# A change to a kernel

A Trainium2 kernel in raw Bass. Each change is traced through the code before it is run; then its result is given, and at the end why.

## The kernel

This version passes the check below. Parts that the changes do not touch are left out, as marked.

~~~python
import concourse.bass as bass
# ... lines 2 to 9 stand in the diff
    B, T, E = out.shape
    TT = T // P
    NT = B * TT
    GP = 16
    C0, C1, C2 = (a.shape[1] // B for a in (x0, x1, x2))
    T1, T2 = idx1.shape[0] // GP, idx2.shape[0] // GP
    EM = w0t.shape[1]
# ... lines 17 to 23 stand in the diff
    TOPK = 2
    NTILE = TOPK * NT + NE - 1
    ROW = E + 2
    ID, GATE = E, E + 1
    EPS = 1e-5
# ... lines 29 to 34 stand in the diff
        def sb(name, shape, dt=fp32):
            return ctx.enter_context(nc.sbuf_tensor(name, shape, dt))
        def ps(name, shape):
            return ctx.enter_context(nc.psum_tensor(name, shape, fp32))
# ... lines 39 to 61 stand in the diff
        lng_b = sb("lng_b", [P, E])
# ... lines 63 to 70 stand in the diff
            def part(shape, dt=fp32):
# ... lines 72 to 77 stand in the diff
                if dt != fp32:
                    a = a.bitcast(dt)
                names = "abcd"[:len(shape) - 1]
                if len(shape) == 2:
                    return a
# ... lines 83 to 98 stand in the diff
        st1 = sb("st1", [P, TT, 6])
        mv1 = sb("mv1", [P, TT, 2])
        rs1 = sb("rs1", [P, TT])
# ... lines 102 to 113 stand in the diff
        onT = sb("onT", [KH, 2 * T])
# ... lines 115 to 132 left out
        iota = sb("iota", [P, NTILE])
# ... lines 134 to 164 left out
        BK = ps("BK", [P, 8, 512])
        S, ST, M0, M1 = BK[:, 0:HU, :], BK[:, HU:2 * HU, :], BK[:, 6, :], BK[:, 7, :]
        H = [BK[:, 2 * p:2 * p + 2, :].rearrange("p b n -> p (b n)")[:, 0:FF] for p in range(2)]
# ... lines 168 to 195 stand in the diff
        def moe_loads(sp):
            sp.wait_ge(s["r_tab"], 1)
            sp.wait_ge(s["sc2"], 16 * NT)
            sp.wait_ge(s["sc1"], 16 * NT)
# ... lines 200 to 288 left out
        def moe_vector(dve):
            done = [0]
# ... lines 291 to 378 left out
        def moe_gpsimd(pool):
# ... lines 380 to 382 left out
            pool.wait_ge(s["pool_r"], B)
# ... lines 384 to 386 left out
            pool.wait_ge(s["r_gate2"], 1)
# ... lines 388 to 394 stand in the diff
                pool.wait_ge(s["m_y"], t + 1)
                pool.wait_ge(s[f"m_meta{p}"], 16 * k + 16)
                wait_prev(pool, s["m_add"], 16 * t)
                nc.gpsimd.tensor_tensor(yg8[p][:, :], ysum[p][:, :], meta[p][:, 1:2].to_broadcast([P, E]),
                                        ALU.mult).then_inc(s["m_yg"], 1)
# ... lines 400 to 410 left out
            with pool.Fori(1, NTILE // 2) as k:
                add(2 * k, k, 0)
                add(2 * k + 1, k, 1)
            add(NTILE - 1, NTILE // 2, 0, more=False)
# ... lines 415 to 430 stand in the diff
                (lnb_b[:, :], ln_b.partition_broadcast(P)),
            ]
# ... lines 433 to 466 stand in the diff
                last.then_inc(s["pe_xT"], 1)
# ... lines 468 to 474 stand in the diff
                    last = nc.tensor.matmul(M0[0:T2, EM:2 * EM], x12T[:, at + c * T2:at + (c + 1) * T2],
# ... lines 476 to 486 stand in the diff
                for c in range(TT):
                    o = M0[:, c * E:(c + 1) * E]
                    nc.tensor.matmul(o, y01[:, c * P:(c + 1) * P], wfa[:, :], start=True, stop=False)
                    last = nc.tensor.matmul(o, y2[:, c * P:(c + 1) * P], wfb[:, :], start=False, stop=True)
                last.then_inc(s["pe_h"], 1)
            def f_x1T(n):
                pe.wait_ge(s["dve_x1"], n + 1)
                for c in range(2):
                    for t in range(TT):
# ... lines 496 to 552 stand in the diff
                    pe.wait_ge(s["dve_v"], i + 1)
                pe.wait_ge(s["act_exp"], U * i + u + 1)
# ... lines 555 to 560 left out
            def b_oT(j, t):
                if t == 0:
                    pe.wait_ge(s["act_oT"], U * j + U)
                else:
                    pe.wait_ge(s["dve_on"], TT * j + t)
                for u in range(U):
                    last = transpose(M1[:, u * HU * 32:(u + 1) * HU * 32], oT[:, u, t * P:(t + 1) * P], HU * 32)
                last.then_inc(s["pe_oT"], 1)
            def b_onT(j):
                pe.wait_ge(s["dve_on"], TT * j + TT)
                for c in range(2):
                    for t in range(TT):
                        f = on[:, t, :, :].rearrange("p h d -> p (h d)")
                        last = transpose(M1[0:KH, (c * TT + t) * P:(c * TT + t + 1) * P],
                                         f[:, c * KH:(c + 1) * KH], P)
                last.then_inc(s["pe_onT"], 1)
            def b_y(j):
# ... lines 578 to 584 left out
            def b_x2T(j):
                pe.wait_ge(s["dve_x2"], j + 1)
                for c in range(2):
                    for t in range(TT):
                        last = transpose(M1[0:KH, (c * TT + t) * P:(c * TT + t + 1) * P],
                                         x2c[:, t, c * KH:(c + 1) * KH], P)
                last.then_inc(s["pe_x2T"], 1)
            def b_lg(j):
                pe.wait_ge(s["act_x2T"], j + 1)
# ... lines 594 to 597 left out
                                                start=(c == 0), stop=(c == 1))
# ... lines 599 to 676 stand in the diff
        def _(act):
            act.wait_ge(s["ld_const"], n_const)
# ... lines 679 to 690 stand in the diff
                wait_prev(act, s["pe_h"], n)
                nc.scalar.activation(y01[:, :], M0[:, 0:T], ACT.Identity, bias=bias01[:, :])
                nc.scalar.activation(y2[0:EM, :], M0[0:EM, T:2 * T], ACT.Identity, bias=bias2[:, :]) \
                    .then_inc(s["act_y"], 1)
            def f_x1T(n):
                act.wait_ge(s["pe_x1T"], n + 1)
# ... lines 697 to 714 stand in the diff
                nc.scalar.activation(pT[u % 2][:, :, :], ST[:, :, :], ACT.Exp).then_inc(s["act_exp"], 1)
            def a_oT(i, u):
                act.wait_ge(s["pe_pv"], U * i + u + 1)
                if u == 0:
                    wait_prev(act, s["pe_oT"], TT * i)
                nc.scalar.activation(oT[:, u, :], M1[0:HU * 32, 0:T], ACT.Copy).then_inc(s["act_oT"], 1)
            def b_onT(j):
                act.wait_ge(s["pe_onT"], j + 1)
                wait_prev(act, s["pe_yat"], j)
                nc.scalar.activation(onT[:, :], M1[0:KH, :], ACT.Copy).then_inc(s["act_onT"], 1)
            def b_x2T(j):
                act.wait_ge(s["pe_x2T"], j + 1)
                wait_prev(act, s["pe_lg"], j)
                nc.scalar.activation(x2T[:, :], M1[0:KH, :], ACT.Copy).then_inc(s["act_x2T"], 1)
            def step(i, p, tok, att, clo):
# ... lines 730 to 774 stand in the diff
                last.then_inc(done_st, 1)
                apart(dve)
# ... lines 777 to 785 left out
            def f_h(n):
                dve.wait_ge(s["pe_h"], n + 1)
                dst = hr[:, ds(TT * n, TT), :]
# ... lines 789 to 791 left out
                dve.wait_ge(s["dve_h"], n + 1)
# ... lines 793 to 795 left out
            def f_x1(n):
                dve.wait_ge(s["pool_rs1"], n + 1)
# ... lines 798 to 808 stand in the diff
                nc.vector.tensor_copy(v[p][:, :, :, 0:HD],
                                      M0[:, 0:TT * E].rearrange("p (t h d) -> p t h d", t=TT, d=HD)) \
# ... lines 811 to 827 stand in the diff
                    wait_prev(dve, s["pe_onT"], j)
                m = M1[:, 0:HEADS * 32].rearrange("p (h d) -> p h d", d=32)
                nc.vector.reciprocal(rden[:, t, :], m[:, :, HD]).then_inc(s["dve_rden"], 1)
                dve.wait_ge(s["dve_rden"], TT * j + t + 1)
# ... lines 832 to 834 left out
            def b_yb(j):
# ... lines 836 to 858 left out
            def b_lg(j):
                dve.wait_ge(s["pe_lg"], j + 1)
                nc.vector.tensor_copy(lg[:, ds(TT * j, TT), :], M1[:, 0:TT * NE].rearrange("p (t e) -> p t e", e=NE)) \
# ... lines 862 to 899 stand in the diff
        def _(pool):
# ... lines 901 to 905 left out
                .then_inc(s["pool_init"], 1)
# ... lines 907 to 915 stand in the diff
                                             bass.IndirectOffsetOnAxis(i1[:, g:g + 1], 0)).then_inc(s["ga1"], 16)
            pool.wait_ge(s["ld_idx0"], 16)
            for c in range(TT):
                for g in range(GP):
# ... lines 920 to 930 stand in the diff
                    .then_inc(s["pool_xs"], 1)
            def rsqrt(rs, mv, var, ready, free, added, done, n):
                pool.wait_ge(ready, n + 1)
                wait_prev(pool, free, n)
# ... lines 935 to 944 stand in the diff
                    rsqrt(rs1, mv1, var1, s["dve_mv1"], s["dve_x1"], s["pool_var1"], s["pool_rs1"], n)
                if clo:
                    hj = hr[:, ds(TT * j, TT), :]
                    pool.wait_ge(s["dve_yn"], j + 1)
                    nc.gpsimd.tensor_tensor(yg[:, :, :], yn[:, :, :], lng_b[:, :].unsqueeze(1).to_broadcast([P, TT, E]),
                                            ALU.mult).then_inc(s["pool_ln"], 1)
                    pool.wait_ge(s["pool_ln"], 2 * j + 1)
                    nc.gpsimd.tensor_tensor(yl[:, :, :], yg[:, :, :], lnb_b[:, :].unsqueeze(1).to_broadcast([P, TT, E]),
# ... lines 953 to 960 stand in the diff
            over_images(pool, step)
# ... lines 962 to 973 left out
def kernel(**inputs):
# ... lines 975 to 980 left out
    B, C, H, _ = x.shape
    T, P = 256, 128
# ... lines 983 to 987 left out
    arrays = {
# ... lines 989 to 995 left out
        "ew1": a["L0_ffn_W1"], "eb1": a["L0_ffn_b1"], "ew2": a["L0_ffn_W2"], "eb2": a["L0_ffn_b2"],
# ... lines 997 to 1003 stand in the diff
    nc = bacc.Bacc("TRN2", target_bir_lowering=False, num_devices=1)
# ... lines 1005 to 1010 left out
~~~

## The check

Each version is built for the chip and then run in the instruction-level simulator with its race detector on. The run must end, and the outputs must be finite and agree with the reference within bounds. A version can fail by a data race, a semaphore race, a deadlock, NaN or inf, wrong values, a read of memory that it has not written, or a refusal by the build. The simulator fills memory that was never written with NaN and refuses most reads of bytes that still belong to an earlier tile.

## Change 1, to the kernel above

~~~diff
--- before.py
+++ after.py
@@ -2,8 +2,8 @@
 from concourse import mybir
 from contextlib import ExitStack
 def vit_tower(nc, x0, x1, x2, w0t, w1t, w2t, b012, wft, bf, idx0, idx1, idx2, w_qkv, w_out, b_out, ln_g, ln_b,
-              wrt, ew1, eb1, ew2, eb2, c_ident, c_tri, c_interp1, c_interp2, c_kone, c_iota, out):
-    fp32, i32 = mybir.dt.float32, mybir.dt.int32
+              wrt, ew1, eb1, ew2, eb2, c_ident, c_tri, c_interp1, c_interp2, c_iota, out):
+    fp32, bf16, i32 = mybir.dt.float32, mybir.dt.bfloat16, mybir.dt.int32
     ALU, ACT, AX = mybir.AluOpType, mybir.ActivationFunctionType, mybir.AxisListType
     ds = bass.ds
     P = 128
@@ -17,7 +17,11 @@
     KH = E // 2
     HD, HEADS = 16, E // 16
     U, HU = 4, HEADS // 4
-    G = HEADS // 4
+    HH = HEADS // 2
+    NPART = 3
+    QPART, KPART = (0, 0, 1, 1, 0, 2), (0, 1, 0, 1, 2, 0)
+    KS = len(QPART) * HD
+    KM = KS + NPART
     NX1, NX2 = GP * C1 // KH, GP * C2 // KH
     NE, DM, FF = ew1.shape
     FC = FF // P
@@ -29,6 +33,8 @@
     SCALE = 1.0 / HD ** 0.5
     HILO = 512 // P
     xs_d = nc.dram_tensor("slot_rows", (NTILE * P, ROW), fp32).ap()
+    g2_d = nc.dram_tensor("level2_patches", (idx2.shape[0], x2.shape[1]), fp32).ap()
+    qk_d = nc.dram_tensor("qk_parts", (2, 2, NPART, E, T), bf16).ap()
     acc_d = nc.dram_tensor("acc_rows", (NT * P + P, E), fp32).ap()
     ctx = ExitStack()
     with ctx:
@@ -39,23 +45,22 @@
         def sem(name):
             return ctx.enter_context(nc.semaphore(name))
         ident = sb("ident", [P, P])
+        ident16 = sb("ident16", [P, P], bf16)
         tri = sb("tri", [P, P])
         ones = sb("ones", [P, P])
-        kone = sb("kone", [P, 1])
         mhalf = sb("mhalf", [P, TT])
         epsc = sb("epsc", [P, TT])
-        m1c = sb("m1c", [T1, T])
-        m2c = sb("m2c", [T2, T])
-        w0s = sb("w0s", [GP * C0, EM])
+        bd = sb("bd", [P, P])
+        rr = sb("rr", [P, T])
+        bd2 = sb("bd2", [P, EM])
+        rr2 = sb("rr2", [P, T])
         w1s = sb("w1s", [KH, NX1, EM])
         w2s = sb("w2s", [KH, NX2, EM])
         bias01 = sb("bias01", [P, 1])
         bias2 = sb("bias2", [EM, 1])
         wfa = sb("wfa", [P, E])
         wfb = sb("wfb", [EM + 1, E])
-        wq = sb("wq", [KH, 2, G * P])
-        wk = sb("wk", [KH, 2, G * P])
-        wv = sb("wv", [KH, 2, E])
+        wqkv = sb("wqkv", [KH, 2, 3 * E])
         wo = sb("wo", [KH, 2, E])
         wr = sb("wr", [KH, 2, NE])
         bout_b = sb("bout_b", [P, E])
@@ -63,8 +68,11 @@
         lnb_b = sb("lnb_b", [P, E])
         i0 = sb("i0", [P, TT, GP], i32)
         i1 = sb("i1", [T1, GP], i32)
-        i2 = sb("i2", [T2, GP], i32)
-        n_shared = GP * B * (C2 + C1 + TT * C0)
+        i2 = sb("i2", [P, T2 * GP // P], i32)
+        g1 = sb("g1", [T1, GP, B * C1])
+        g0 = sb("g0", [P, TT, GP, B * C0])
+        g2 = sb("g2", [P, T2 * GP // P, B * C2])
+        n_shared = 17000
         shared = sb("shared", [P, n_shared])
         def carve():
             at = [0]
@@ -72,6 +80,8 @@
                 n = 1
                 for d in shape[1:]:
                     n *= d
+                if dt == bf16:
+                    n //= 2
                 a = shared[0:shape[0], at[0]:at[0] + n]
                 at[0] += n
                 assert at[0] <= n_shared
@@ -83,16 +93,10 @@
                 return a.rearrange(f"p ({' '.join(names)}) -> p {' '.join(names)}",
                                    **dict(zip(names[1:], shape[2:])))
             return part
-        early = carve()
-        g2 = early([T2, GP, B * C2])
-        g1 = early([T1, GP, B * C1])
-        g0 = early([P, TT, GP, B * C0])
         xs0 = sb("xs0", [P, TT, GP, C0])
         xs1 = sb("xs1", [T1, GP, C1])
-        xs2 = sb("xs2", [T2, GP, C2])
-        x0T = sb("x0T", [GP * C0, T])
+        xs2 = [sb(f"xs2{p}", [T2, GP, C2]) for p in range(2)]
         x12T = sb("x12T", [KH, NX1 * T1 + NX2 * T2])
-        o12 = sb("o12", [T1, 2 * EM])
         y01 = sb("y01", [P, T])
         y2 = sb("y2", [EM + 1, T])
         hr = sb("hr", [P, NT, E])
@@ -102,12 +106,17 @@
         var1 = sb("var1", [P, TT])
         xn1 = sb("xn1", [P, TT, E])
         x1T = sb("x1T", [KH, 2, T])
-        qT = [sb(f"qT{p}", [P, G, T]) for p in range(2)]
-        kT = [sb(f"kT{p}", [P, G, T]) for p in range(2)]
+        early = carve()
+        qk = early([KH, 2, NPART, 2, T], bf16)
+        qkr = [early([KH, 2 * T]) for which in range(2)]
+        qs = [early([KM, HEADS, T], bf16) for p in range(2)]
+        ks = [early([KM, HEADS, T], bf16) for p in range(2)]
         v = [sb(f"v{p}", [P, TT, HEADS, 2 * HD]) for p in range(2)]
-        negmax = sb("negmax", [P, TT, HEADS, 32])
-        qa = sb("qa", [P, G, T])
-        pT = [sb(f"pT{p}", [P, HU, 2 * T]) for p in range(2)]
+        negmax = sb("negmax", [P, TT, HEADS])
+        nmr = sb("nmr", [P, 2, TT, HH])
+        nm = sb("nm", [P, 2, TT, NPART, HH], bf16)
+        nmT = sb("nmT", [NPART * HH, 2, T], bf16)
+        pT = [early([P, HU, 2 * T]) for p in range(2)]
         oT = sb("oT", [HU * 32, U, T])
         rden = sb("rden", [P, TT, HEADS])
         on = sb("on", [P, TT, HEADS, HD])
@@ -168,28 +177,35 @@
         XT = [BK[:, 4 + p, :] for p in range(2)]
         Y = [BK[:, 6 + p, 0:E] for p in range(2)]
         names = ("ld_const ld_idx0 ld_idx1 ld_idx2 ga0 ga1 ga2 ld_w dve_init pool_init pool_zero ld_pad pool_xs "
-                 "pe_xT pe_o12 pe_y pe_h pe_x1T pe_q01 pe_q2k0 pe_k12 pe_v pe_s pe_nmT pe_st pe_pv "
-                 "pe_oT pe_onT pe_yat pe_x2T pe_lg act_xT act_o12 act_y act_x1T act_q01 act_q2k0 act_exp "
-                 "act_oT act_onT act_x2T dve_max dve_qa dve_on dve_rden dve_h dve_st1 dve_mv1 dve_x1 dve_k12 dve_v "
+                 "pe_xT pe_o12 pe_y pe_h pe_x1T pe_q pe_k pe_v pe_s pe_nmT pe_st pe_pv "
+                 "pe_oT pe_onT pe_yat pe_x2T pe_lg act_xT act_o12 act_y act_x1T act_q act_k act_nmT act_exp "
+                 "act_oT act_onT act_x2T dve_max dve_nmp dve_nm dve_on dve_rden dve_h dve_st1 dve_mv1 dve_x1 dve_q dve_k dve_q3 dve_k3 pool_q pool_k dve_v "
                  "dve_yb dve_st2 dve_mv2 dve_yn dve_st3 dve_mv3 dve_x2 dve_lg pool_rs1 pool_rs2 pool_rs3 "
-                 "pool_var1 pool_var2 pool_var3 pool_ln pool_h2 pool_r st_acc "
+                 "ld_xs20 ld_xs21 st_g2 st_qk0 st_qk1 ld_qk0 ld_qk1 ld_mx0 ld_mx1 pool_var1 pool_var2 pool_var3 pool_ln pool_h2 pool_r st_acc "
                  "r_dve r_ls r_exp r_cnt pe_rank pe_tot r_slot r_gate1 r_gate2 r_tab sc1 sc2 "
                  "m_x0 m_x1 m_wa0 m_wa1 m_wb0 m_wb1 m_b0 m_b1 m_tr m_xT m_s1 m_gelu m_s2 m_y m_yg m_add m_meta0 m_meta1 out_done").split()
         s = {n: sem(n) for n in names}
-        n_const = 20 * 16
+        N_QK = 16 * 2 * len(QPART)
+        n_const = 16 * 16
         block = ctx.enter_context(nc.Block())
         def over_images(eng, step):
             step(-1, 1, True, False, False)
             step(0, 0, True, True, False)
             step(1, 1, True, True, True)
             step(2, 0, True, True, True)
-            with eng.Fori(1, (B - 2) // 2) as k:
+            with eng.Fori(1, B // 2 - 2) as k:
                 step(2 * k + 1, 1, True, True, True)
                 step(2 * k + 2, 0, True, True, True)
+            step(B - 3, (B - 3) % 2, True, True, True)
+            step(B - 2, (B - 2) % 2, True, True, True)
             step(B - 1, (B - 1) % 2, False, True, True)
             step(B, B % 2, False, False, True)
         def apart(eng):
             eng.wait_ge(s["ld_const"], n_const)
+        def more(n):
+            return not isinstance(n, int) or n + 1 < B
+        def half(i, p):
+            return (i - p) // 2
         def wait_prev(eng, which, count):
             if not (isinstance(count, int) and count <= 0):
                 eng.wait_ge(which, count)
@@ -388,7 +404,7 @@
             for t in range(NT):
                 nc.gpsimd.indirect_dma_start(xs_d, bass.IndirectOffsetOnAxis(slot[1][:, t:t + 1], 0),
                                              xrow[:, t, :], None).then_inc(s["sc2"], 16)
-            pool.wait_ge(s["st_acc"], 16 * B)
+            pool.wait_ge(s["st_acc"], 16)
             def load_meta(t, p):
                 pool.dma_start(meta[p][:, :], xs_d[ds(t * P, P), E:ROW]).then_inc(s[f"m_meta{p}"], 16)
             def add(t, k, p, more=True):
@@ -415,16 +431,15 @@
         @block.sync
         def _(sp):
             sp.dma_start(i0[:, :, :], idx0.rearrange("(c p g) -> p c g", c=TT, g=GP)).then_inc(s["ld_idx0"], 16)
-            sp.dma_start(i2[:, :], idx2.rearrange("(p g) -> p g", g=GP)).then_inc(s["ld_idx2"], 16)
+            sp.dma_start(i2[:, :], idx2.rearrange("(p c) -> p c", p=P)).then_inc(s["ld_idx2"], 16)
             sp.dma_start(i1[:, :], idx1.rearrange("(p g) -> p g", g=GP)).then_inc(s["ld_idx1"], 16)
             consts = [
-                (ident[:, :], c_ident), (tri[:, :], c_tri), (kone[:, :], c_kone), (m1c[:, :], c_interp1),
-                (m2c[:, :], c_interp2), (iota[:, :], c_iota), (w0s[:, :], w0t),
+                (ident[:, :], c_ident), (tri[:, :], c_tri), (iota[:, :], c_iota),
                 (w1s[:, :, :], w1t.rearrange("(c p) e -> p c e", p=KH)),
                 (w2s[:, :, :], w2t.rearrange("(c p) e -> p c e", p=KH)),
                 (bias01[:, :], b012[0:P, :]), (bias2[:, :], b012[P:P + EM, :]),
                 (wfa[:, :], wft[0:P, :]), (wfb[0:EM, :], wft[P:E, :]), (wfb[EM:EM + 1, :], bf),
-                (wv[:, :, :], w_qkv[:, 2 * E:3 * E].rearrange("(c p) n -> p c n", p=KH)),
+                (wqkv[:, :, :], w_qkv.rearrange("(c p) n -> p c n", p=KH)),
                 (wo[:, :, :], w_out.rearrange("(c p) n -> p c n", p=KH)),
                 (wr[:, :, :], wrt.rearrange("(c p) n -> p c n", p=KH)),
                 (bout_b[:, :], b_out.partition_broadcast(P)), (lng_b[:, :], ln_g.partition_broadcast(P)),
@@ -433,34 +448,66 @@
             for dst, src in consts:
                 sp.dma_start(dst, src).then_inc(s["ld_const"], 16)
             sp.wait_ge(s["dve_init"], 1)
-            for dst, at in ((wq, 0), (wk, E)):
-                for c in range(2):
-                    sp.dma_start(dst[:, c, :].rearrange("p (h d) -> p h d", d=32)[:, :, 0:HD],
-                                 w_qkv[c * KH:(c + 1) * KH, at:at + E].rearrange("p (h d) -> p h d", d=HD)) \
-                        .then_inc(s["ld_w"], 16)
+            for dst, src in ((bd[0:GP * C0, 0:EM], w0t), (rr[P - T1:P, :], c_interp1), (rr2[0:T2, :], c_interp2)):
+                sp.dma_start(dst, src).then_inc(s["ld_w"], 16)
             sp.wait_ge(s["pool_init"], 3)
             sp.dma_start(xs_d.rearrange("(t p) n -> p t n", p=P),
                          padrow[:, :].unsqueeze(1).to_broadcast([P, NTILE, ROW])).then_inc(s["ld_pad"], 16)
             sp.dma_start(acc_d[NT * P:NT * P + P, :], padrow[:, 0:E]).then_inc(s["ld_pad"], 16)
-            with sp.Fori(0, B) as j:
-                sp.wait_ge(s["pool_r"], j + 1)
-                sp.dma_start(acc_d[ds(j * T, T), :].rearrange("(t p) e -> p t e", p=P),
-                             hr[:, ds(TT * j, TT), :]).then_inc(s["st_acc"], 16)
+            def a_mx(i, p, v):
+                sp.wait_ge(s["act_nmT"], 2 * i + v + 1)
+                for part in range(NPART):
+                    sp.dma_start(qs[p][KS + part:KS + part + 1, v * HH:(v + 1) * HH, :],
+                                 nmT[part * HH:(part + 1) * HH, v, :]).then_inc(s[f"ld_mx{v}"], 16)
+            def f_qk(n, p, m):
+                apart(sp)
+                sp.wait_ge(s["dve_k3"], n + 1)
+                wait_prev(sp, s["pe_st"], U * (n - 1))
+                sp.dma_start(qk_d[p].rearrange("a b (c r) t -> r a b c t", r=KH), qk[:, :, :, :, :]) \
+                    .then_inc(s[f"st_qk{p}"], 16)
+                sp.wait_ge(s[f"st_qk{p}"], 16 * m + 16)
+                for dst, a, parts in ((qs[p], 0, QPART), (ks[p], 1, KPART)):
+                    for r, b in enumerate(parts):
+                        sp.dma_start(dst[r * HD:(r + 1) * HD, :, :],
+                                     qk_d[p, a, b].rearrange("(h d) t -> d h t", d=HD)) \
+                            .then_inc(s[f"ld_qk{p}"], 16)
+            def f_xs2(n, p):
+                wait_prev(sp, s["pe_xT"], n - 1)
+                sp.dma_start(xs2[p][:, :, :], g2_d.rearrange("(t g) (b c) -> b t g c", g=GP, c=C2)[ds(n, 1)]
+                             .rearrange("a t g c -> (a t) g c")).then_inc(s[f"ld_xs2{p}"], 16)
+            def step(i, p, tok, att, clo):
+                if tok and more(i + 1):
+                    f_xs2(i + 2, p)
+                if att:
+                    a_mx(i, p, 0)
+                    a_mx(i, p, 1)
+                if tok:
+                    f_qk(i + 1, 1 - p, half(i + 1, 1 - p))
+            sp.wait_ge(s["ga2"], 16 * (T2 * GP // P))
+            sp.dma_start(g2_d.rearrange("(p c) n -> p c n", p=P), g2[:, :, :]).then_inc(s["st_g2"], 16)
+            sp.wait_ge(s["st_g2"], 16)
+            f_xs2(0, 0)
+            over_images(sp, step)
+            sp.wait_ge(s["pool_r"], B)
+            sp.dma_start(acc_d[0:NT * P, :].rearrange("(t p) e -> p t e", p=P), hr[:, :, :]).then_inc(s["st_acc"], 16)
             moe_loads(sp)
         @block.tensor
         def _(pe):
             pe.wait_ge(s["ld_const"], n_const)
-            pe.wait_ge(s["ld_w"], 64)
-            pe.wait_ge(s["dve_init"], 2)
+            pe.wait_ge(s["ld_w"], 48)
+            pe.wait_ge(s["dve_init"], 3)
             def transpose(dst, src, n):
                 return nc.tensor.matmul(dst, src, ident[0:n, 0:n], start=True, stop=True, is_transpose=True)
-            def f_xT(n):
+            def f_xT(n, p):
+                if isinstance(n, int) and n == 0:
+                    pe.wait_ge(s["pool_xs"], 1)
+                    pe.wait_ge(s["ld_xs20"], 16)
                 for c in range(TT):
                     transpose(M0[0:GP * C0, c * P:(c + 1) * P], xs0[:, c, :, :].rearrange("p g c -> p (g c)"), P)
                 f = xs1[:, :, :].rearrange("p g c -> p (g c)")
                 for c in range(NX1):
                     transpose(M0[0:KH, T + c * T1:T + (c + 1) * T1], f[:, c * KH:(c + 1) * KH], T1)
-                f = xs2[:, :, :].rearrange("p g c -> p (g c)")
+                f = xs2[p][:, :, :].rearrange("p g c -> p (g c)")
                 at = T + NX1 * T1
                 for c in range(NX2):
                     last = transpose(M0[0:KH, at + c * T2:at + (c + 1) * T2], f[:, c * KH:(c + 1) * KH], T2)
@@ -468,7 +515,7 @@
             def f_o12(n):
                 pe.wait_ge(s["act_xT"], n + 1)
                 for c in range(NX1):
-                    nc.tensor.matmul(M0[0:T1, 0:EM], x12T[:, c * T1:(c + 1) * T1], w1s[:, c, :],
+                    nc.tensor.matmul(M0[P - T1:P, 0:EM], x12T[:, c * T1:(c + 1) * T1], w1s[:, c, :],
                                      start=(c == 0), stop=(c == NX1 - 1))
                 at = NX1 * T1
                 for c in range(NX2):
@@ -476,11 +523,9 @@
                                             w2s[:, c, :], start=(c == 0), stop=(c == NX2 - 1))
                 last.then_inc(s["pe_o12"], 1)
             def f_y(n):
-                apart(pe)
                 pe.wait_ge(s["act_o12"], n + 1)
-                nc.tensor.matmul(M0[0:EM, 0:T], w0s[:, :], x0T[:, :], start=True, stop=True)
-                nc.tensor.matmul(M0[EM:2 * EM, 0:T], o12[:, 0:EM], m1c[:, :], start=True, stop=True)
-                nc.tensor.matmul(M0[0:EM, T:2 * T], o12[0:T2, EM:2 * EM], m2c[:, :], start=True, stop=True) \
+                nc.tensor.matmul(M0[:, 0:T], bd[:, :], rr[:, :], start=True, stop=True)
+                nc.tensor.matmul(M0[0:EM, T:2 * T], bd2[:, :], rr2[:, :], start=True, stop=True) \
                     .then_inc(s["pe_y"], 1)
             def f_h(n):
                 pe.wait_ge(s["act_y"], n + 1)
@@ -496,57 +541,47 @@
                         last = transpose(M0[0:KH, (c * TT + t) * P:(c * TT + t + 1) * P],
                                          xn1[:, t, c * KH:(c + 1) * KH], P)
                 last.then_inc(s["pe_x1T"], 1)
-            def project(dst, w, g):
-                for c in range(2):
-                    last = nc.tensor.matmul(dst, w[:, c, g * P:(g + 1) * P], x1T[:, c, :],
-                                            start=(c == 0), stop=(c == 1))
-                return last
-            def f_q01(n):
-                pe.wait_ge(s["act_x1T"], n + 1)
-                project(M0[:, 0:T], wq, 0)
-                project(M0[:, T:2 * T], wq, 1).then_inc(s["pe_q01"], 1)
-            def f_q2k0(n):
-                pe.wait_ge(s["act_q01"], n + 1)
-                project(M0[:, 0:T], wq, 2)
-                project(M0[:, T:2 * T], wk, 0).then_inc(s["pe_q2k0"], 1)
-            def f_k12(n):
-                pe.wait_ge(s["act_q2k0"], n + 1)
-                project(M0[:, 0:T], wk, 1)
-                project(M0[:, T:2 * T], wk, 2).then_inc(s["pe_k12"], 1)
+            def f_qk(n, which, free, done):
+                pe.wait_ge(free, n + 1)
+                for h in range(2):
+                    at = which * E + h * KH
+                    for c in range(2):
+                        last = nc.tensor.matmul(M0[0:KH, h * T:(h + 1) * T], wqkv[:, c, at:at + KH], x1T[:, c, :],
+                                                start=(c == 0), stop=(c == 1))
+                last.then_inc(done, 1)
             def f_v(n):
-                pe.wait_ge(s["dve_k12"], n + 1)
+                pe.wait_ge(s["dve_k"], n + 1)
                 for t in range(TT):
                     for c in range(2):
                         last = nc.tensor.matmul(M0[:, t * E:(t + 1) * E], x1T[:, c, t * P:(t + 1) * P],
-                                                wv[:, c, :], start=(c == 0), stop=(c == 1))
+                                                wqkv[:, c, 2 * E:3 * E], start=(c == 0), stop=(c == 1))
                 last.then_inc(s["pe_v"], 1)
             def a_s(i, p, u):
                 if u == 0:
-                    pe.wait_ge(s["act_q2k0"], i + 1)
-                    pe.wait_ge(s["dve_k12"], i + 1)
+                    pe.wait_ge(s[f"ld_qk{p}"], N_QK * half(i, p) + N_QK)
                 wait_prev(pe, s["dve_max"], U * i + u)
                 for t in range(TT):
                     for a in range(HU):
-                        g, r = divmod(HU * u + a, 4)
-                        rows = slice(32 * r, 32 * r + 32)
-                        last = nc.tensor.matmul(S[:, a, t * T:(t + 1) * T], qT[p][rows, g, t * P:(t + 1) * P],
-                                                kT[p][rows, g, :], start=True, stop=True)
+                        h = HU * u + a
+                        last = nc.tensor.matmul(S[:, a, t * T:(t + 1) * T], qs[p][0:KS, h, t * P:(t + 1) * P],
+                                                ks[p][0:KS, h, :], start=True, stop=True)
                 last.then_inc(s["pe_s"], 1)
-            def a_nmT(i, g):
-                pe.wait_ge(s["dve_max"], U * i + g + 2)
+            def a_nmT(i, v):
+                pe.wait_ge(s["dve_nm"], 2 * i + v + 1)
                 for t in range(TT):
-                    last = transpose(M1[:, t * P:(t + 1) * P],
-                                     negmax[:, t, 4 * g:4 * g + 4, :].rearrange("p h d -> p (h d)"), P)
+                    last = nc.tensor.matmul(M1[0:NPART * HH, t * P:(t + 1) * P],
+                                            nm[:, v, t, :, :].rearrange("p a h -> p (a h)"), ident16[:, :],
+                                            start=True, stop=True)
                 last.then_inc(s["pe_nmT"], 1)
             def a_st(i, p, u):
-                pe.wait_ge(s["dve_qa"], G * i + min(u + 1, G))
+                if u % 2 == 0:
+                    pe.wait_ge(s[f"ld_mx{u // 2}"], 16 * NPART * (i + 1))
                 wait_prev(pe, s["act_exp"], U * i + u)
                 for t in range(TT):
                     for a in range(HU):
-                        g, r = divmod(HU * u + a, 4)
-                        rows = slice(32 * r, 32 * r + 32)
-                        last = nc.tensor.matmul(ST[:, a, t * T:(t + 1) * T], kT[p][rows, g, t * P:(t + 1) * P],
-                                                qa[rows, g, :], start=True, stop=True)
+                        h = HU * u + a
+                        last = nc.tensor.matmul(ST[:, a, t * T:(t + 1) * T], ks[p][:, h, t * P:(t + 1) * P],
+                                                qs[p][:, h, :], start=True, stop=True)
                 last.then_inc(s["pe_st"], 1)
             def a_pv(i, p, u):
                 if u == 0:
@@ -599,78 +634,75 @@
                 last.then_inc(s["pe_lg"], 1)
             def step(i, p, tok, att, clo):
                 n, j = i + 1, i - 1
+                if tok:
+                    f_xT(n, 1 - p)
+                if clo:
+                    b_oT(j, 0)
                 if att:
                     a_s(i, p, 0)
                 if clo:
-                    b_oT(j, 0)
+                    b_oT(j, 1)
+                if tok:
+                    f_o12(n)
                 if att:
                     a_s(i, p, 1)
                 if clo:
-                    b_oT(j, 1)
+                    b_onT(j)
+                if tok:
+                    f_y(n)
                 if att:
                     if clo:
-                        pe.wait_ge(s["dve_on"], TT * j + TT)
-                    if tok:
-                        pe.wait_ge(s["dve_v"], n)
-                        pe.wait_ge(s["pool_xs"], n + 1)
+                        pe.wait_ge(s["act_onT"], j + 1)
                     a_nmT(i, 0)
-                if tok:
-                    if not att:
-                        pe.wait_ge(s["pool_xs"], n + 1)
-                    f_xT(n)
+                    a_s(i, p, 2)
+                if tok:
+                    f_h(n)
+                if clo:
+                    if att:
+                        pe.wait_ge(s["act_nmT"], 2 * i + 1)
+                    b_y(j)
+                if att:
+                    a_s(i, p, 3)
+                    pe.wait_ge(s["dve_yb"], j + 1) if clo else pe.wait_ge(s["act_nmT"], 2 * i + 1)
+                    a_nmT(i, 1)
+                if tok:
+                    f_x1T(n)
                 if att:
                     a_st(i, p, 0)
-                    a_s(i, p, 2)
-                if tok:
-                    f_o12(n)
+                if tok:
+                    f_qk(n, 0, s["act_x1T"], s["pe_q"])
+                if att:
+                    pe.wait_ge(s["act_nmT"], 2 * i + 2)
+                    a_pv(i, p, 0)
+                    a_st(i, p, 1)
+                if tok:
+                    f_qk(n, 1, s["dve_q"], s["pe_k"])
+                if att:
+                    pe.wait_ge(s["act_oT"], U * i + 1)
+                    a_pv(i, p, 1)
+                    a_st(i, p, 2)
+                if clo:
+                    pe.wait_ge(s["act_oT"], U * i + 2) if att else pe.wait_ge(s["dve_yb"], j + 1)
+                    b_x2T(j)
+                if att:
+                    pe.wait_ge(s["act_x2T"], j + 1) if clo else pe.wait_ge(s["act_oT"], U * i + 2)
+                    a_pv(i, p, 2)
+                    a_st(i, p, 3)
+                if tok:
+                    if more(n):
+                        pe.wait_ge(s[f"ld_xs2{p}"], 16 * half(n + 1, p) + 16)
+                        pe.wait_ge(s["pool_xs"], n + 2)
+                    f_v(n)
                 if clo:
                     if att:
-                        pe.wait_ge(s["dve_qa"], G * i + 1)
-                    b_onT(j)
-                if att:
-                    pe.wait_ge(s["act_onT"], j + 1) if clo else pe.wait_ge(s["dve_qa"], G * i + 1)
-                    a_nmT(i, 1)
-                    a_st(i, p, 1)
-                if tok:
-                    f_y(n)
-                if att:
-                    pe.wait_ge(s["dve_qa"], G * i + 2)
-                    a_pv(i, p, 0)
-                    a_s(i, p, 3)
-                if clo:
-                    if att:
-                        pe.wait_ge(s["act_oT"], U * i + 1)
-                    b_y(j)
-                if tok:
-                    f_h(n)
-                if att:
-                    pe.wait_ge(s["dve_yb"], j + 1) if clo else pe.wait_ge(s["act_oT"], U * i + 1)
-                    a_nmT(i, 2)
-                    a_st(i, p, 2)
-                    pe.wait_ge(s["dve_qa"], G * i + 3)
-                    a_pv(i, p, 1)
-                    a_st(i, p, 3)
-                if tok:
-                    f_x1T(n)
-                if att:
-                    pe.wait_ge(s["act_oT"], U * i + 2)
-                    a_pv(i, p, 2)
-                if tok:
-                    f_q01(n)
-                    f_q2k0(n)
-                if att:
-                    pe.wait_ge(s["act_oT"], U * i + 3)
+                        pe.wait_ge(s["act_oT"], U * i + 3)
+                    b_lg(j)
+                if att:
+                    pe.wait_ge(s["dve_lg"], j + 1) if clo else pe.wait_ge(s["act_oT"], U * i + 3)
                     a_pv(i, p, 3)
                 if tok:
-                    f_k12(n)
-                if clo:
-                    pe.wait_ge(s["act_oT"], U * i + 4) if att else pe.wait_ge(s["dve_yb"], j + 1)
-                    b_x2T(j)
-                    b_lg(j)
-                if tok:
-                    f_v(n)
-                if clo and att:
-                    pe.wait_ge(s["dve_lg"], j + 1)
+                    apart(pe)
+                    pe.wait_ge(s["dve_v"], n + 1)
             over_images(pe, step)
             moe_tensor(pe)
         @block.scalar
@@ -679,12 +711,12 @@
             def f_xT(n):
                 act.wait_ge(s["pe_xT"], n + 1)
                 wait_prev(act, s["pe_y"], n)
-                nc.scalar.activation(x0T[:, :], M0[0:GP * C0, 0:T], ACT.Copy)
+                nc.scalar.activation(rr[0:GP * C0, :], M0[0:GP * C0, 0:T], ACT.Copy)
                 nc.scalar.activation(x12T[:, :], M0[0:KH, T:2 * T], ACT.Copy).then_inc(s["act_xT"], 1)
             def f_o12(n):
                 act.wait_ge(s["pe_o12"], n + 1)
-                nc.scalar.activation(o12[:, 0:EM], M0[0:T1, 0:EM], ACT.Copy)
-                nc.scalar.activation(o12[0:T2, EM:2 * EM], M0[0:T2, EM:2 * EM], ACT.Copy) \
+                nc.scalar.activation(bd[P - T1:P, EM:2 * EM], M0[P - T1:P, 0:EM], ACT.Copy)
+                nc.scalar.activation(bd2[0:T2, :], M0[0:T2, EM:2 * EM], ACT.Copy) \
                     .then_inc(s["act_o12"], 1)
             def f_y(n):
                 act.wait_ge(s["pe_y"], n + 1)
@@ -697,18 +729,15 @@
                 wait_prev(act, s["pe_v"], n)
                 nc.scalar.activation(x1T[:, :, :].rearrange("p c t -> p (c t)"), M0[0:KH, :], ACT.Copy) \
                     .then_inc(s["act_x1T"], 1)
-            def f_q01(n, p):
-                act.wait_ge(s["pe_q01"], n + 1)
-                wait_prev(act, s["pe_s"], U * (n - 1))
-                wait_prev(act, s["pe_st"], U * (n - 1))
-                wait_prev(act, s["dve_qa"], G * (n - 1))
-                nc.scalar.activation(qT[p][:, 0:2, :].rearrange("p g t -> p (g t)"), M0[:, :], ACT.Copy,
-                                     scale=SCALE).then_inc(s["act_q01"], 1)
-            def f_q2k0(n, p):
-                act.wait_ge(s["pe_q2k0"], n + 1)
-                nc.scalar.activation(qT[p][:, 2, :], M0[:, 0:T], ACT.Copy, scale=SCALE)
-                nc.scalar.activation(kT[p][:, 0, :], M0[:, T:2 * T], ACT.Identity, bias=kone[:, :]) \
-                    .then_inc(s["act_q2k0"], 1)
+            def f_qk(n, p, which, scale, ready, done):
+                act.wait_ge(ready, n + 1)
+                if which == 0:
+                    wait_prev(act, s[f"st_qk{1 - p}"], 16 * half(n + 1, 1 - p))
+                nc.scalar.activation(qk[:, which, 0, :, :].rearrange("p h t -> p (h t)"), M0[0:KH, :], ACT.Copy,
+                                     scale=scale).then_inc(done, 1)
+            def a_nmT(i, v):
+                act.wait_ge(s["pe_nmT"], 2 * i + v + 1)
+                nc.scalar.activation(nmT[:, v, :], M1[0:NPART * HH, 0:T], ACT.Copy).then_inc(s["act_nmT"], 1)
             def a_exp(i, u):
                 act.wait_ge(s["pe_st"], U * i + u + 1)
                 wait_prev(act, s["pe_pv"], U * i + u - 1)
@@ -730,45 +759,49 @@
                 n, j = i + 1, i - 1
                 if tok:
                     f_xT(n)
+                    f_o12(n)
+                if clo:
+                    b_onT(j)
+                if tok:
+                    f_y(n)
+                if att:
+                    a_nmT(i, 0)
+                    a_nmT(i, 1)
+                if tok:
+                    f_x1T(n)
                 if att:
                     a_exp(i, 0)
                 if tok:
-                    f_o12(n)
-                if clo:
-                    b_onT(j)
-                if att:
+                    f_qk(n, 1 - p, 0, SCALE, s["pe_q"], s["act_q"])
+                if att:
+                    a_oT(i, 0)
                     a_exp(i, 1)
                 if tok:
-                    f_y(n)
-                if att:
-                    a_oT(i, 0)
+                    f_qk(n, 1 - p, 1, 1.0, s["pe_k"], s["act_k"])
+                if att:
+                    a_oT(i, 1)
                     a_exp(i, 2)
-                    a_oT(i, 1)
+                if clo:
+                    b_x2T(j)
+                if att:
+                    a_oT(i, 2)
                     a_exp(i, 3)
-                if tok:
-                    f_x1T(n)
-                if att:
-                    a_oT(i, 2)
-                if tok:
-                    f_q01(n, 1 - p)
-                    f_q2k0(n, 1 - p)
-                if att:
                     a_oT(i, 3)
-                if clo:
-                    b_x2T(j)
             over_images(act, step)
             moe_scalar(act)
         @block.vector
         def _(dve):
-            nc.vector.memset(wq[:, :, :], 0.0)
-            nc.vector.memset(wk[:, :, :], 0.0).then_inc(s["dve_init"], 1)
+            for a in (bd, rr, bd2):
+                nc.vector.memset(a[:, :], 0.0)
+            nc.vector.memset(rr2[:, :], 0.0).then_inc(s["dve_init"], 1)
             for p in range(2):
                 nc.vector.memset(v[p][:, :, :, :], 1.0)
-            nc.vector.memset(negmax[:, :, :, :], 0.0)
+                nc.vector.memset(ks[p][KS:KM, :, :], 1.0)
             nc.vector.memset(ones[:, :], 1.0)
             nc.vector.memset(y2[EM:EM + 1, :], 1.0).then_inc(s["dve_init"], 1)
             dve.wait_ge(s["dve_init"], 2)
             dve.wait_ge(s["ld_const"], n_const)
+            nc.vector.tensor_copy(ident16[:, :], ident[:, :]).then_inc(s["dve_init"], 1)
             def norm_stats(src, st, mv, done_st, done_mv, n):
                 for t in range(TT):
                     last = nc.vector.bn_stats(st[:, t, :], src(t))
@@ -798,11 +831,16 @@
                 wait_prev(dve, s["pe_x1T"], n)
                 normalize(lambda t: xn1[:, t, :], lambda t: hr[:, ds(TT * n + t, 1), :].rearrange("p a e -> p (a e)"),
                           mv1, rs1).then_inc(s["dve_x1"], 1)
-            def f_k12(n, p):
-                dve.wait_ge(s["pe_k12"], n + 1)
-                wait_prev(dve, s["pe_st"], U * (n - 1))
-                nc.vector.tensor_scalar(kT[p][:, 1:3, :].rearrange("p g t -> p (g t)"), M0[:, :], kone[:, :],
-                                        None, ALU.add).then_inc(s["dve_k12"], 1)
+            def f_qk(n, which, scale, ready, done):
+                dve.wait_ge(ready, n + 1)
+                nc.vector.scalar_tensor_tensor(qkr[which][:, :], M0[0:KH, :], scale,
+                                               qk[:, which, 0, :, :].rearrange("p h t -> p (h t)"),
+                                               ALU.mult, ALU.subtract).then_inc(done, 1)
+            def f_qk3(n, which, ready, done):
+                dve.wait_ge(ready, n + 1)
+                nc.vector.tensor_tensor(qk[:, which, 2, :, :].rearrange("p h t -> p (h t)"), qkr[which][:, :],
+                                        qk[:, which, 1, :, :].rearrange("p h t -> p (h t)"),
+                                        ALU.subtract).then_inc(done, 1)
             def f_v(n, p):
                 dve.wait_ge(s["pe_v"], n + 1)
                 wait_prev(dve, s["pe_pv"], U * (n - 1))
@@ -811,17 +849,21 @@
                     .then_inc(s["dve_v"], 1)
             def a_max(i, u):
                 dve.wait_ge(s["pe_s"], U * i + u + 1)
-                if u == 0:
-                    wait_prev(dve, s["pe_nmT"], G * i)
-                nc.vector.tensor_reduce(negmax[:, :, HU * u:HU * u + HU, HD].rearrange("p t h -> p h t"),
+                nc.vector.tensor_reduce(negmax[:, :, HU * u:HU * u + HU].rearrange("p t h -> p h t"),
                                         S[:, :, :].rearrange("p a (t k) -> p a t k", t=TT), AX.X, ALU.max,
                                         negate=True).then_inc(s["dve_max"], 1)
-            def a_qa(i, p, g):
-                dve.wait_ge(s["pe_nmT"], G * i + g + 1)
-                if g == 0:
-                    wait_prev(dve, s["pe_st"], U * i)
-                nc.vector.tensor_tensor(qa[:, g, :], M1[:, 0:T], qT[p][:, g, :], ALU.add) \
-                    .then_inc(s["dve_qa"], 1)
+            def a_nm(i, v):
+                dve.wait_ge(s["dve_max"], U * i + 2 * v + 2)
+                wait_prev(dve, s["pe_nmT"], 2 * i)
+                m, at = negmax[:, :, v * HH:(v + 1) * HH], NPART * (2 * i + v)
+                nc.vector.tensor_copy(nm[:, v, :, 0, :], m).then_inc(s["dve_nmp"], 1)
+                dve.wait_ge(s["dve_nmp"], at + 1)
+                nc.vector.tensor_tensor(nmr[:, v, :, :], m, nm[:, v, :, 0, :], ALU.subtract).then_inc(s["dve_nmp"], 1)
+                dve.wait_ge(s["dve_nmp"], at + 2)
+                nc.vector.tensor_copy(nm[:, v, :, 1, :], nmr[:, v, :, :]).then_inc(s["dve_nmp"], 1)
+                dve.wait_ge(s["dve_nmp"], at + 3)
+                nc.vector.tensor_tensor(nm[:, v, :, 2, :], nmr[:, v, :, :], nm[:, v, :, 1, :], ALU.subtract) \
+                    .then_inc(s["dve_nm"], 1)
             def b_on(j, t):
                 dve.wait_ge(s["pe_oT"], TT * j + t + 1)
                 if t == 0:
@@ -862,38 +904,41 @@
                     .then_inc(s["dve_lg"], 1)
             def step(i, p, tok, att, clo):
                 n, j = i + 1, i - 1
+                if clo:
+                    b_on(j, 0)
                 if att:
                     a_max(i, 0)
                 if clo:
-                    b_on(j, 0)
+                    b_on(j, 1)
                 if att:
                     a_max(i, 1)
-                if clo:
-                    b_on(j, 1)
-                if att:
-                    a_qa(i, p, 0)
+                    a_nm(i, 0)
                     a_max(i, 2)
-                    a_qa(i, p, 1)
+                if tok:
+                    f_h(n)
+                if clo:
+                    b_yb(j)
+                if att:
                     a_max(i, 3)
-                if clo:
-                    b_yb(j)
-                if tok:
-                    f_h(n)
-                if att:
-                    a_qa(i, p, 2)
+                    a_nm(i, 1)
+                if tok:
+                    f_x1(n)
                 if clo:
                     b_yn(j)
                 if tok:
-                    f_x1(n)
+                    f_qk(n, 0, SCALE, s["act_q"], s["dve_q"])
                 if clo:
                     b_stats(j)
                 if tok:
-                    f_k12(n, 1 - p)
+                    f_qk3(n, 0, s["pool_q"], s["dve_q3"])
+                    f_qk(n, 1, 1.0, s["act_k"], s["dve_k"])
                 if clo:
                     b_x2(j)
+                if tok:
+                    f_qk3(n, 1, s["pool_k"], s["dve_k3"])
+                    f_v(n, 1 - p)
+                if clo:
                     b_lg(j)
-                if tok:
-                    f_v(n, 1 - p)
             over_images(dve, step)
             moe_vector(dve)
         @block.gpsimd
@@ -907,9 +952,9 @@
             nc.gpsimd.iota(xrow[:, :, ID].bitcast(i32), [[P, NT]], base=0, channel_multiplier=1) \
                 .then_inc(s["pool_init"], 1)
             pool.wait_ge(s["ld_idx2"], 16)
-            for g in range(GP):
-                nc.gpsimd.indirect_dma_start(g2[:, g, :], None, x2,
-                                             bass.IndirectOffsetOnAxis(i2[:, g:g + 1], 0)).then_inc(s["ga2"], 16)
+            for c in range(T2 * GP // P):
+                nc.gpsimd.indirect_dma_start(g2[:, c, :], None, x2,
+                                             bass.IndirectOffsetOnAxis(i2[:, c:c + 1], 0)).then_inc(s["ga2"], 16)
             pool.wait_ge(s["ld_idx1"], 16)
             for g in range(GP):
                 nc.gpsimd.indirect_dma_start(g1[:, g, :], None, x1,
@@ -920,11 +965,10 @@
                     nc.gpsimd.indirect_dma_start(g0[:, c, g, :], None, x0,
                                                  bass.IndirectOffsetOnAxis(i0[:, c, g:g + 1], 0)) \
                         .then_inc(s["ga0"], 16)
-            for k, n in (("ga2", GP), ("ga1", GP), ("ga0", TT * GP)):
+            for k, n in (("ga1", GP), ("ga0", TT * GP)):
                 pool.wait_ge(s[k], 16 * n)
             def f_xs(n):
                 wait_prev(pool, s["pe_xT"], n)
-                nc.gpsimd.tensor_copy(xs2[:, :, :], g2[:, :, ds(n * C2, C2)])
                 nc.gpsimd.tensor_copy(xs1[:, :, :], g1[:, :, ds(n * C1, C1)])
                 nc.gpsimd.tensor_copy(xs0[:, :, :, :].rearrange("p t g c -> p (t g) c"),
                                       g0[:, :, :, ds(n * C0, C0)].rearrange("p t g c -> p (t g) c")) \
@@ -935,10 +979,17 @@
                 nc.gpsimd.tensor_tensor(var[:, :], mv[:, :, 1], epsc[:, :], ALU.add).then_inc(added, 1)
                 pool.wait_ge(added, n + 1)
                 nc.gpsimd.tensor_tensor(rs[:, :], var[:, :], mhalf[:, :], ALU.pow).then_inc(done, 1)
+            def f_qk2(n, which, ready, done):
+                apart(pool)
+                pool.wait_ge(ready, n + 1)
+                nc.gpsimd.tensor_copy(qk[:, which, 1, :, :].rearrange("p h t -> p (h t)"), qkr[which][:, :]) \
+                    .then_inc(done, 1)
             def step(i, p, tok, att, clo):
                 n, j = i + 1, i - 1
-                if tok:
-                    f_xs(n)
+                if isinstance(n, int) and n == 0:
+                    f_xs(0)
+                if tok and more(n):
+                    f_xs(n + 1)
                 if clo:
                     rsqrt(rs2, mv2, var2, s["dve_mv2"], s["dve_yn"], s["pool_var2"], s["pool_rs2"], j)
                 if tok:
@@ -953,8 +1004,15 @@
                                             ALU.add).then_inc(s["pool_ln"], 1)
                     pool.wait_ge(s["pool_ln"], 2 * j + 2)
                     nc.gpsimd.tensor_tensor(hj, hj, yl[:, :, :], ALU.add).then_inc(s["pool_h2"], 1)
+                    apart(pool)
                     pool.wait_ge(s["pool_h2"], j + 1)
+                if tok:
+                    f_qk2(n, 0, s["dve_q"], s["pool_q"])
+                if clo:
                     rsqrt(rs3, mv3, var3, s["dve_mv3"], s["dve_x2"], s["pool_var3"], s["pool_rs3"], j)
+                if tok:
+                    f_qk2(n, 1, s["dve_k"], s["pool_k"])
+                if clo:
                     pool.wait_ge(s["dve_x2"], j + 1)
                     nc.gpsimd.tensor_copy(xrow[:, ds(TT * j, TT), 0:E], x2c[:, :, :])
                     nc.gpsimd.tensor_tensor(hj, hj, x2c[:, :, :], ALU.add).then_inc(s["pool_r"], 1)
@@ -997,7 +1055,6 @@
         "c_ident": np.eye(P, dtype=np.float32), "c_tri": np.triu(np.ones((P, P), np.float32), 1),
         "c_interp1": _interpolation(a[k + "idx1"].size // 16, T),
         "c_interp2": _interpolation(a[k + "idx2"].size // 16, T),
-        "c_kone": (np.arange(P) % 32 == 16).astype(np.float32)[:, None],
         "c_iota": np.tile(np.arange(2 * B * T // P + 15, dtype=np.float32), (P, 1)),
     }
     arrays = {n: np.ascontiguousarray(v) for n, v in arrays.items()}
~~~

### Trace

1. Hunk by hunk.
- Signature: `c_kone` goes, `bf16` enters. `G` becomes `HH`; `NPART`, `QPART`, `KPART`, `KS`, `KM` are new. DRAM scratch `g2_d`, `qk_d` is new.
- SBUF: `bd`, `rr`, `bd2`, `rr2`, `wqkv`, `ident16` replace older tiles. `g0`, `g1`, `g2` leave `shared`; `qk`, `qkr`, `qs`, `ks`, `pT` enter it. `xs2` is doubled; `nm`, `nmr`, `nmT` are new.
- Semaphores renamed, `n_const` 16*16, `over_images` peels two more steps, `more` and `half` added.
- SP: new loads, `f_xs2`, `a_mx`, `f_qk`, and one accumulator store, so Pool waits `st_acc` 16.
- PE, Act, DVE and Pool: split-bf16 q/k, max through matmul rows, new step order on M0 and M1.

2. Sizes. `onT [KH, 2*T]` is copied from one bank and T=256. `x12T` must fill T columns. E=192 (KH=96, HEADS=12, HU=3, HH=6) and EM=64 fit `wfb` and `bias01`. KS = 6*16 = 96, KM = 99. The carve uses 1536 + 2*512 + 2*1536 + 2*1536 + 2*1536 = 11776 words, below 17000. Five-dimensional `qk` needs four names, and `"abcd"` has four. Removed `qT`, `kT`, `qa`, `pT`, `wq`, `wk` and the wide `negmax` free more than the added tiles appear to take. The late carve's size is left out.

3. Constants. The list counts ident, tri, iota, w1s, w2s, two biases, wfa, two wfb, wqkv, wo, wr, bout, lng, lnb: 16, equal to `n_const`. `ld_w` gets three DMAs, 48. `dve_init` is raised three times, and PE waits for 3, so the memsets of `ks[p][KS:KM]` (start 96, a legal quadrant) and the `ident16` copy precede every matmul.

4. Are the zero rows of `bd` and `rr` written? DVE clears both, SP waits `dve_init` 1, then fills corners. Act writes `rr[0:GP*C0]` only after `pe_xT`, hence after PE saw 3. Block product: rows 0:64 give w0.x0, rows 64:128 give o1.m1. `M0[P - T1:P, 0:EM]` with T1=64 starts at partition 64, a valid column tile. Act copies it to the same partitions of `bd`. Rewriting `rr`, `x12T` and `bd` for n waits on `pe_y` ≥ n at the head of Act's `f_xT`.

5. Level-2 patches. Row p*2+c goes to `g2[p,c]` and is stored in the same order; `(t g) (b c)` picks image n. SP waits for all gathers and for `st_g2`. `f_xs2(n,p)` waits `pe_xT` ≥ n-1, so image n-2, the buffer's last reader, is finished. PE for n+1=1: p=1, half(1,1)=0, waits `ld_xs21` ≥ 16; for 3, ≥ 32. Image 0 has its explicit waits.

6. Loop edges. `Fori(1, B // 2 - 2)` ends at i=B-4 (the old form ended at B-2 before B-1), then B-3, B-2, B-1, B. No image is skipped. At i=B-2, n=B-1 and `more` is false; SP, Pool and PE agree. B comes from the input; the old shared size formula fits a B well above 4.

7. Splitting q and k. Act writes part 0 as bf16(scale*M0); DVE forms scale*M0 - part0 with one PSUM input; Pool rounds it to part 1; DVE subtracts to part 2. Waits: `act_q` → `dve_q` → `pool_q` → `dve_q3`, likewise for k. Is M0 overwritten while Act still reads q? PE's k projection waits `dve_q`, itself behind `act_q`. `f_v` waits `dve_k`. Is `qk` overwritten while its store reads? For n=1 Act waits `st_qk0` ≥ 16*half(2,0)=16; n=2 waits `st_qk1` ≥ 16. Both name image n-1's store.

8. Reload. SP waits `dve_k3`, stores, waits the full count on `st_qk{p}`, then issues 12 loads of [16,12,256]. `N_QK` = 192 matches. Could a load overwrite `qs[p]` in use? `pe_st` ≥ U*(n-1) covers image n-2; its `a_s` precedes its `a_st` on PE, where the Trainium skill's TensorE page says matmuls complete in program order. The six pairs omit only terms of order 2^-24 and smaller.

9. The maximum. DVE `a_nm` waits `dve_max` U*i+2v+2; `dve_nmp` moves by 3 per call, matching `at`. This matters, because the skill's VectorE page says same-engine read-after-write needs a semaphore; each dependent pair here has one. `nm` reuse waits `pe_nmT` ≥ 2i. The matmul with `ident16` gives 18 rows, part-major, exactly what `nmT[part * HH:(part + 1) * HH, v, :]` slices. Each DMA moves 6*256 elements into one partition; the shapes [1,6,256] and [6,256] differ, equal in count. No printed line shows the builder refusing that.

10. Is `nmT` rewritten while its DMA reads? PE's `a_st(i-1, 2v)` waited `ld_mx{v}` ≥ 48*i before `a_nmT(i, v)`, and Act waits that. `a_st` at u=0 and 2 needs heads 0-5 and 6-11: right halves. K=99 rows are all written, 96-98 by `a_mx`.

11. M1 hand-overs in a full step: `b_oT` after `act_oT` U*j+U; `b_oT(j,1)` and `b_onT` after `dve_on`; nmT 0 after `act_onT`; `b_y` after `act_nmT` 2i+1; nmT 1 after `dve_yb`; pv 0 after `act_nmT` 2i+2; pv 1 after `act_oT` +1; x2T after +2; pv 2 after `act_x2T`; lg after +3; pv 3 after `dve_lg`. Each reader is drained. At i=0 and i=B the conditional alternatives cover it.

12. Deadlock? PE's a_st 0 needs SP's `a_mx`, needing Act `a_nmT`, placed before `f_x1T`. SP waits there before `f_qk(i+1)`, whose needs come later. DVE: `f_qk` q needs `b_yn`, needing Pool rs2, which precedes rs1 but is fed by `b_yb`, ahead of `f_x1`. Pool's qk2 q follows `pool_h2`; rs3 needs `b_stats`, ahead of `f_qk3` q. DVE `b_x2` follows `act_k`, fed by PE's k projection ahead of `b_x2T`. Act alternates oT and exp as PE alternates pv and st. Next-step `f_xT` waits `dve_v`. Middle and edge trips close.

13. Does MoE reuse of `shared` collide? `moe_loads` waits `r_tab` and the scatters; routing needs `dve_lg` of the last image, behind its `b_on` and so behind all pv reads of `pT`. The router body is left out. The single store waits `pool_r` ≥ B, and Pool's 16 matches one DMA.

14. Forecast: no fault found. The riskiest new access is the `qs` maximum rows written by DMA, closed by `pe.wait_ge(s[f"ld_mx{u // 2}"], 16 * NPART * (i + 1))`. Residual doubt lies with the differing DMA shapes and the `//` on a loop register expression in `half`, both builder matters. The version should pass.

Verdict before the run: it passes the check (chance of passing: 77 in 100).

### Result

The version passed the check.

## Why change 1 passed

A near version failed with a semaphore race:

~~~text
SemaphoreRace: SP (I-106) increments semaphore 175:ld_mx0 from 48 to 64 and is not ordered after PE (I-661)'s wait for it >= 48, which can be met by SP (I-102) (incremented it to 16), SP (I-103) (incremented it to 32), SP (I-104) (incremented it to 48) and also by SP (I-103) (incremented it to 32), SP (I-104) (incremented it to 48) and this update: on hardware the wait may pass after either.
~~~

From that version to this one:

~~~diff
--- before.py
+++ after.py
@@ -459,5 +459,5 @@
                 for part in range(NPART):
                     sp.dma_start(qs[p][KS + part:KS + part + 1, v * HH:(v + 1) * HH, :],
-                                 nmT[part * HH:(part + 1) * HH, v, :]).then_inc(s[f"ld_mx{p}"], 16)
+                                 nmT[part * HH:(part + 1) * HH, v, :]).then_inc(s[f"ld_mx{v}"], 16)
             def f_qk(n, p, m):
                 apart(sp)
@@ -576,5 +576,5 @@
             def a_st(i, p, u):
                 if u % 2 == 0:
-                    pe.wait_ge(s[f"ld_mx{p}"], 16 * NPART * (2 * half(i, p) + u // 2 + 1))
+                    pe.wait_ge(s[f"ld_mx{u // 2}"], 16 * NPART * (i + 1))
                 wait_prev(pe, s["act_exp"], U * i + u)
                 for t in range(TT):
~~~

The risky spot is the DMA of the negated-maximum rows into `qs[p]`. In the near version, v=0 and v=1 of one image both incremented `ld_mx{p}`. At i=0, u=0, PE waited for 16 * 3 * (0 + 0 + 1) = 48.

The message says I-102, I-103 and I-104 can meet that wait. So can I-103 and I-104 together with I-106, which takes the count from 48 to 64. I-102 to I-104 are likely the three v=0 loads, and I-106 the first v=1 load. Nothing held v=1 back until PE had passed the wait or until the three v=0 loads had landed, so 48 did not prove that all three v=0 rows had landed.

The passing lines are `.then_inc(s[f"ld_mx{v}"], 16)` and `pe.wait_ge(s[f"ld_mx{u // 2}"], 16 * NPART * (i + 1))`. Now the next increments of `ld_mx{v}` belong to image i+1. SP issues them after `act_nmT` reaches 2(i+1)+v+1. That needs PE's `a_nmT(i + 1, v)`, which stands after PE's wait in `a_st(i, p, 2 * v)`.

The deciding rule is in the message, and the Trainium skill's DMA page states the hazard: two DMAs in flight on one semaphore can fill each other's count.

On a chip. No chip run of this version is shown, and a pass in the simulator leaves that open.

The trace in hindsight. Step 10 decided it: "waited `ld_mx{v}` ≥ 48*i before `a_nmT(i, v)`, and Act waits that" is the chain that also orders the next increments. The trace used it only for reuse of `nmT` and never asked which increments can meet the wait; step 14 cites the wait line alone. The pass settles the two builder doubts of step 14: the differing DMA shapes and `//` on a loop value in `half`. Step 6's remark on B is a guess from the old size formula, and step 13 leans on the left-out router body.

To carry over. When DMAs for two parts of one image signal a waiting engine, check that each later DMA's increment of the same semaphore is ordered after the earlier part's wait or after the increments which that wait counts; follow the chain from either to the next increment.
